# A change to a kernel

A Trainium2 kernel in Tile. Each change is traced through the code before it is run; then its result is given, and at the end why.

## The inputs

The reference program's inputs, by name, type and shape:

~~~text
x: float32 [8, 256, 320]
ctx_2048: float32 [8, 256, 512]
fside_S_0: float32 [256]
L0_xattn_Wq: float32 [320, 320]
L0_xattn_Wk: float32 [320, 512]
L0_xattn_Wv: float32 [320, 512]
L0_xattn_Wk_ip: float32 [320, 512]
L0_xattn_Wv_ip: float32 [320, 512]
L0_xattn_Wo: float32 [320, 320]
L0_xattn_bo: float32 [320]
L1_xattn_W_q: float32 [320, 320]
L1_xattn_W_k: float32 [512, 320]
L1_xattn_W_v: float32 [512, 320]
L1_xattn_W_k_ip: float32 [512, 320]
L1_xattn_W_v_ip: float32 [512, 320]
L1_xattn_W_out: float32 [320, 320]
L1_xattn_b_out: float32 [320]
~~~

## The kernel

This version passes the check below.

~~~python
from contextlib import ExitStack
import concourse.bass as bass
import concourse.tile as tile
from concourse import mybir
from concourse.masks import make_identity
from concourse._compat import with_exitstack
F32 = mybir.dt.float32
AF = mybir.ActivationFunctionType
ALU = mybir.AluOpType
AX = mybir.AxisListType
P = 128
B, S, C = 8, 256, 320
T, E = 256, 512
H, D = 20, 16
NE = E // P
CH = (0, 128, 192)
NC = len(CH)
QUADS = [(m, [8 * m + 2 * j + i for j in range(4)], i) for m in range(2) for i in range(2)]
QUADS += [(2, [16, 18, 17, 19], 2)]
NQ = len(QUADS)
NH = S // P
NPAIR = H // 2
HP = P // 2
QP = P // 4
TXT0 = 77
TXT1 = 252
NIP = T - TXT1
TC1 = TXT1 // 2
SCALE = 0.25
SEM_SCALE = 0.5
EPS2 = 1e-24
WV = D + NIP
W1 = WV + TC1
W2 = WV + TXT1
SHIFT = NQ + 1
@with_exitstack
def kernel_body(
    ctx: ExitStack,
    tc: tile.TileContext,
    x: bass.AP,
    xT: bass.AP,
    enc: bass.AP,
    encT: bass.AP,
    mask: bass.AP,
    WqT: bass.AP,
    WkT: bass.AP,
    WvT: bass.AP,
    WkipT: bass.AP,
    WvipT: bass.AP,
    WoT: bass.AP,
    bo: bass.AP,
    Wq1: bass.AP,
    Wk1: bass.AP,
    Wv1: bass.AP,
    Wkip1: bass.AP,
    Wvip1: bass.AP,
    Wo1: bass.AP,
    bo1: bass.AP,
    out: bass.AP,
):
    nc = tc.nc
    ET = mybir.EngineType
    ctx.enter_context(
        tc.manual_schedule(engines={ET.PE, ET.DVE, ET.Activation, ET.Pool})
    )
    const = ctx.enter_context(tc.tile_pool(name="const", bufs=1))
    io = ctx.enter_context(tc.tile_pool(name="io", bufs=2))
    bp = ctx.enter_context(tc.tile_pool(name="bp", bufs=2))
    work = ctx.enter_context(tc.tile_pool(name="work", bufs=3))
    small = ctx.enter_context(tc.tile_pool(name="small", bufs=2))
    PS = bass.MemoryType.PSUM
    ps_sc = ctx.enter_context(tc.tile_pool(name="ps_sc", bufs=1, space=PS))
    ps_mm = ctx.enter_context(tc.tile_pool(name="ps_mm", bufs=2, space=PS))
    ps_y = ctx.enter_context(tc.tile_pool(name="ps_y", bufs=2, space=PS))
    def mm_tile(name):
        return ps_mm.tile([P, 512], F32, tag="mm", name=name)
    def bc(ap, shape):
        return ap.to_broadcast(shape)
    def twice(*ts):
        for t in ts:
            nc.gpsimd.tensor_copy(t[:, :, C:], t[:, :, C - HP : C])
    def new_c(name, again=0):
        t = const.tile([P, NC, C + again], F32, tag=name, name=name)
        nc.gpsimd.memset(t[0:64, 2, :], 0.0)
        return t
    def new_e(name, pool=const, tag=None, again=0):
        return pool.tile([P, NE, C + again], F32, tag=tag or name, name=name)
    def load_c(t, w, eng):
        eng.dma_start(out=t[:, 0:2, 0:C], in_=w[0:256, :].rearrange("(m p) c -> p m c", p=P))
        eng.dma_start(out=t[64:128, 2, 0:C], in_=w[256:320, :])
    def load_e(t, w, eng):
        n = min(C, t.shape[2])
        eng.dma_start(out=t[:, :, 0:n], in_=w[:, 0:n].rearrange("(k p) c -> p k c", p=P))
    def load_part(t, at, w, c0, c1, eng):
        eng.dma_start(
            out=t[:, :, at : at + c1 - c0], in_=w[:, c0:c1].rearrange("(k p) c -> p k c", p=P)
        )
    def load_xT(b, eng):
        t = io.tile([P, NC, S], F32, tag="xT", name=f"xT_{b}", bufs=1)
        eng.dma_start(out=t[:, 0:2, :], in_=xT[b, 0:256, :].rearrange("(m p) s -> p m s", p=P))
        eng.dma_start(out=t[:, 2, :], in_=xT[b, CH[2] :, :])
        bat[b]["xT"] = t
    def load_encT(b, eng):
        t = io.tile([P, NE, T], F32, tag="encT", name=f"encT_{b}")
        eng.dma_start(out=t, in_=encT[b].rearrange("(k p) t -> p k t", p=P))
        bat[b]["encT"] = t
    def load_resid(b):
        r = bat[b]
        r["x"] = io.tile([P, NH, C], F32, tag="x", name=f"x_{b}", bufs=1)
        nc.sync.dma_start(out=r["x"], in_=x[b].rearrange("(n p) c -> p n c", p=P))
        for half in range(NH):
            nc.gpsimd.tensor_tensor(r["x"][:, half, :], r["x"][:, half, :], bo_b, ALU.add)
    bat = [{} for _ in range(B)]
    load_xT(0, nc.sync)
    load_encT(0, nc.sync)
    wq, wq1 = new_c("wq", HP), new_c("wq1", HP)
    wo, wo1 = new_c("wo"), new_c("wo1")
    wk, wkip = [
        [const.tile([P, NE, n], F32, tag=f"{name}{n}", name=f"{name}{n}") for n in (P, C + HP - P)]
        for name in ("wk", "wkip")
    ]
    wk1 = const.tile([P, NE, C - HP], F32, tag="wk1", name="wk1")
    wv, wvip, wv1 = new_e("wv"), new_e("wvip"), new_e("wv1", again=NIP)
    wkip1, wvip1 = new_e("wkip1", bp, "gv0", HP), new_e("wvip1", bp, "gv1")
    bo_b = const.tile([P, C], F32, tag="bo_b", name="bo_b")
    bo1_b = const.tile([P, C], F32, tag="bo1_b", name="bo1_b")
    load_c(wq, WqT, nc.scalar)
    load_part(wk[0], 0, WkT, 0, P, nc.scalar)
    load_part(wkip[0], 0, WkipT, 0, P, nc.scalar)
    load_e(wv, WvT, nc.sync)
    load_e(wvip, WvipT, nc.sync)
    for w, given in ((wk, WkT), (wkip, WkipT)):
        load_part(w[1], 0, given, P, C, nc.sync)
        load_part(w[1], C - P, Wk1, C - HP, C, nc.sync)
    zeros = work.tile([P, S], F32, tag="qz", name="zeros", bufs=2)
    nc.vector.memset(zeros, 0.0)
    ps = mm_tile("zeros")
    for i in range(4):
        nc.tensor.matmul(ps[:, :S], zeros[:, :P], zeros, start=True, stop=True)
    one = small.tile([P, 1], F32, tag="one", name="one", bufs=1)
    nc.vector.memset(one, 0.0)
    nc.scalar.activation(one, one, AF.Exp)
    ident = const.tile([P, P], F32, tag="ident", name="ident")
    make_identity(nc, ident)
    def band(t, parts, n, step):
        nc.gpsimd.memset(t, 1.0)
        nc.gpsimd.affine_select(
            out=t, in_=t, compare_op=ALU.is_ge, fill=0.0, base=0,
            pattern=[[-step, n]], channel_multiplier=1,
        )
        nc.gpsimd.affine_select(
            out=t, in_=t, compare_op=ALU.is_ge, fill=0.0, base=step - 1,
            pattern=[[step, n]], channel_multiplier=-1,
        )
    head_m = const.tile([P, 8], F32, tag="head_m", name="head_m")
    band(head_m, P, 8, D)
    quad_m = const.tile([P, 3], F32, tag="quad_m", name="quad_m")
    nc.vector.tensor_reduce(
        quad_m[:, 0:2], head_m.rearrange("p (j i) -> p i j", i=2), AX.X, ALU.add
    )
    nc.vector.tensor_tensor(quad_m[:, 2:3], head_m[:, 0:1], head_m[:, 2:3], ALU.add)
    for j in (5, 7):
        nc.vector.tensor_tensor(quad_m[:, 2:3], quad_m[:, 2:3], head_m[:, j : j + 1], ALU.add)
    tok_m = const.tile([P, 2], F32, tag="tok_m", name="tok_m")
    nc.gpsimd.memset(tok_m, 1.0)
    nc.gpsimd.affine_select(
        out=tok_m[:, 0:1], in_=tok_m[:, 0:1], compare_op=ALU.is_ge, fill=0.0,
        base=TXT0 - 1, pattern=[[0, 1]], channel_multiplier=-1,
    )
    nc.gpsimd.affine_select(
        out=tok_m[:, 1:2], in_=tok_m[:, 1:2], compare_op=ALU.is_ge, fill=0.0,
        base=-TXT0, pattern=[[0, 1]], channel_multiplier=1,
    )
    hn_m = const.tile([H * NIP, H], F32, tag="hn_m", name="hn_m")
    band(hn_m, H * NIP, H, NIP)
    def columns(w, k, m):
        if isinstance(w, list):
            w, m = (w[0], 0) if m == 0 else (w[1], m - 1)
        return w[:, k, m * P : (m + 1) * P]
    twice(wq)
    NB = B * NIP
    ipnT = const.tile([P, NE, NB], F32, tag="ipnT", name="ipnT")
    kipA = const.tile([P, NC, NB], F32, tag="kipA", name="kipA")
    vipA = const.tile([NB, C], F32, tag="vipA", name="vipA")
    ip = {}
    def ip_squares(_):
        ip["n"] = work.tile([NB, E], F32, tag="et1", name="ip_n", bufs=2)
        ip["rn"] = small.tile([NB, 1], F32, tag="ip_rn", name="ip_rn", bufs=1)
        nc.vector.tensor_tensor_reduce(
            ip["n"], ip_sb, ip_sb, op0=ALU.mult, op1=ALU.add,
            scale=1.0, scalar=0.0, accum_out=ip["rn"],
        )
        nc.vector.tensor_scalar_max(ip["rn"], ip["rn"], EPS2)
    def ip_norm(_):
        nc.scalar.activation(ip["rn"], ip["rn"], AF.Sqrt)
        nc.vector.reciprocal(ip["rn"], ip["rn"])
        nc.vector.tensor_scalar_mul(ip["n"], ip_sb, ip["rn"])
    def ip_T(_):
        ip["T"] = work.tile([P, NE, NB], F32, tag="aT", name="ipT", bufs=2)
        ps = mm_tile("ps_ipT")
        for i, src in enumerate((ip_sb, ip["n"])):
            for k in range(NE):
                nc.tensor.transpose(
                    ps[:, (i * NE + k) * NB : (i * NE + k + 1) * NB],
                    src[:, k * P : (k + 1) * P],
                    ident[:NB, :NB],
                )
        for i, dst in enumerate((ip["T"], ipnT)):
            nc.vector.tensor_copy(
                dst.rearrange("p k n -> p (k n)"), ps[:, i * NE * NB : (i + 1) * NE * NB]
            )
    def ip_k(m):
        ps = mm_tile(f"ps_kip_{m}")
        for k in range(NE):
            nc.tensor.matmul(
                ps[:, :NB],
                columns(wkip1, k, m),
                ip["T"][:, k, :],
                start=(k == 0),
                stop=(k == NE - 1),
            )
        nc.vector.tensor_copy(kipA[:, m, :], ps[:, :NB])
    def ip_v(_):
        ps = mm_tile("ps_vip")
        project_rows(ps[:NB, :C], lambda k: ip["T"][:, k, :], wvip1)
        nc.vector.tensor_copy(vipA, ps[:NB, :C])
    def project_q(dst, src, w, ms, name):
        ps = mm_tile(f"{name}_{ms[0]}")
        for n, m in enumerate(ms):
            for i in range(NC):
                nc.tensor.matmul(
                    ps[:, n * S : (n + 1) * S],
                    columns(w, i, m),
                    src[:, i, :],
                    start=(i == 0),
                    stop=(i == NC - 1),
                )
        nc.scalar.mul(
            dst[:, ms[0] : ms[-1] + 1, :].rearrange("p m s -> p (m s)"),
            ps[:, : len(ms) * S],
            SCALE,
        )
    def project_k(parts, m, name):
        ps = mm_tile(f"{name}_{m}")
        for w, t0, t1, rhs in parts:
            for k in range(NE):
                nc.tensor.matmul(
                    ps[:, t0:t1],
                    columns(w, k, m),
                    rhs(k),
                    start=(k == 0),
                    stop=(k == NE - 1),
                )
        return ps
    def project_rows(ps, lhsT, w):
        for k in range(NE):
            nc.tensor.matmul(ps, lhsT(k), w[:, k, :], start=(k == 0), stop=(k == NE - 1))
    def transposed(src, dst, name):
        ps = mm_tile(f"{name}_ps")
        for m, c0 in enumerate(CH):
            nc.tensor.transpose(ps[:, m * P : (m + 1) * P], src[:, c0 : c0 + P], ident)
        nc.vector.tensor_copy(dst, ps[:, : NC * P].rearrange("p (m s) -> p m s", m=NC))
    def project_out(aT, w, resid, dst, name):
        ps = mm_tile(f"{name}_o")
        for m in range(NC):
            nc.tensor.matmul(
                ps[:, :C], aT[:, m, :], w[:, m, :], start=(m == 0), stop=(m == NC - 1)
            )
        nc.vector.tensor_tensor(dst, ps[:, :C], resid, ALU.add)
    def attn_T(attn, name):
        aT = work.tile([P, NC, P], F32, tag="aT", name=f"{name}_aT", bufs=2)
        transposed(attn, aT, f"{name}_aT")
        return aT
    def masked_q(qT, u, name):
        m, _, i = QUADS[u]
        qz = work.tile([P, S], F32, tag="qz", name=f"{name}_qz", bufs=2)
        nc.gpsimd.tensor_scalar_mul(qz, qT[:, m, :], quad_m[:, i : i + 1])
        return qz
    def scores(qz, kT, u, name):
        sc = [ps_sc.tile([P, NH, T], F32, tag=f"sc{j}", name=f"{name}_{j}") for j in range(4)]
        for half in range(NH):
            for j in range(4):
                rows = slice(j * QP, (j + 1) * QP)
                nc.tensor.matmul(
                    sc[j][:, half, :],
                    qz[rows, half * P : (half + 1) * P],
                    kT(j)[rows, :],
                    start=True,
                    stop=True,
                )
        return sc
    def unit(layer, b, g, sc, home):
        name = f"{layer}_{b}_{g}"
        nmx = (P, 2, NH, 2) if layer == 0 else (P, 2, NH)
        def pairs(pool, shape, tag, bufs):
            return [
                pool.tile(list(shape), F32, tag=tag, name=f"{tag}_{name}_{x}", bufs=bufs)
                for x in range(2)
            ]
        return {
            "b": b,
            "g": g,
            "sc": sc,
            "nmx": pairs(small, nmx, f"nmx{layer}", 4),
            "e": pairs(work, (P, 2, NH, T), f"e{home}", 2 + home),
            "et": pairs(work, (P, 2, 2, NH, P), f"et{home}", 2),
        }
    def transposed_probs(u, j, tn, t0, copy=None):
        x, i = divmod(j, 2)
        ps = u["sc"][j][:tn].rearrange("p n t -> p (n t)")
        v = ps.rearrange("p (c n s) -> p c n s", c=2, n=NH)
        for c in range(2):
            for half in range(NH):
                nc.tensor.transpose(
                    v[:, c, half, :],
                    u["e"][x][:, i, half, t0 + c * tn : t0 + (c + 1) * tn],
                    ident,
                )
        copy = copy or (nc.vector.tensor_copy if j < 3 else nc.scalar.copy)
        copy(u["et"][x][:tn, i].rearrange("p c n s -> p (c n s)"), ps)
    q0 = const.tile([P, NC, S], F32, tag="q0", name="q0")
    k0 = const.tile([P, NC, T], F32, tag="k0", name="k0")
    v0 = [const.tile([P, 2, H, 2, D], F32, tag=f"v0_{i}", name=f"v0_{i}") for i in range(2)]
    for t in v0:
        nc.gpsimd.memset(t[:, 1, :, 0, :], 0.0)
    q1 = const.tile([P, NC, S], F32, tag="q1", name="q1")
    W_K1 = T + TC1 + NIP
    k1 = const.tile([P, 2, W_K1], F32, tag="k1", name="k1")
    k1c = [const.tile([P, W_K1], F32, tag=f"k1c_{i}", name=f"k1c_{i}") for i in range(2)]
    def l0_q(b, ms):
        project_q(q0, bat[b]["xT"], wq, ms, f"q0_{b}")
    kt = const.tile([P, NC, TXT0], F32, tag="kt", name="kt")
    def load_texts(b):
        t = io.tile([P, NE, 2, TXT0], F32, tag="texts", name=f"texts_{b}", bufs=1)
        for i in range(2):
            nc.sync.dma_start(
                out=t[:, :, i, :],
                in_=encT[b + 1 - i].rearrange("(k p) t -> p k t", p=P)[:, :, :TXT0],
            )
        bat[b]["texts"] = t
    def l0_k(b, m):
        encT_b = bat[b]["encT"]
        two, kept = b >= 2 and b % 2 == 0, b >= 2 and b % 2 == 1
        ip = lambda k: encT_b[:, k, TXT0:T]
        if two:
            t0 = TXT0
            text = bat[b]["texts"]
            parts = [
                (wk, 0, 2 * TXT0, lambda k: text[:, k, :, :].rearrange("p i t -> p (i t)")),
                (wkip, 2 * TXT0, TXT0 + T, ip),
            ]
        elif kept:
            t0 = -TXT0
            parts = [(wkip, 0, T - TXT0, ip)]
        else:
            t0 = 0
            parts = [(wk, 0, TXT0, lambda k: encT_b[:, k, :TXT0]), (wkip, TXT0, T, ip)]
        ps = project_k(parts, m, f"k0_{b}")
        first = TXT0 if kept else 0
        low, high, kc = slice(0, HP), slice(HP, P), k1c[b % 2]
        if m < 2:
            nc.scalar.copy(k0[:, m, first:T], ps[:, t0 + first : t0 + T])
            if kept:
                nc.gpsimd.tensor_copy(k0[:, m, :TXT0], kt[:, m, :])
        else:
            for rows in (low, high):
                nc.scalar.copy(k0[rows, m, first:T], ps[low, t0 + first : t0 + T])
                if kept:
                    nc.scalar.copy(k0[rows, m, :TXT0], kt[low, m, :])
            for rows in (low, high):
                nc.scalar.copy(kc[rows, NIP + first : T], ps[high, t0 + first : t0 + TXT1])
                if kept:
                    nc.scalar.copy(kc[rows, NIP : NIP + TXT0], kt[high, m, :])
        if two:
            nc.scalar.copy(kt[:, m, :], ps[:, :TXT0])
    def l0_v(b, i):
        ps = mm_tile(f"v0_{b}_{i}")
        cols = slice(0, P) if i < 2 else slice(P, T)
        project_rows(ps[:, :C], lambda k: bat[b]["encT"][:, k, cols], wv if i == 0 else wvip)
        v = ps[:, :C].rearrange("p (h d) -> p h d", d=D)
        if i < 2:
            nc.scalar.mul(v0[b % 2][:, 0, :, i, :], v, tok_m[:, i : i + 1])
        else:
            nc.scalar.copy(v0[b % 2][:, 1, :, 1, :], v)
    SPAN0 = ((0, TXT0), (TXT0, T))
    def l0_begin(b, g):
        u = unit(0, b, g, scores(qz[0], lambda j: k0[:, QUADS[g][0], :], g, f"sc0_{b}_{g}"), 0)
        u["den"] = small.tile([P, NH, 4, 2], F32, tag="den0", name=f"den0_{b}_{g}")
        return u
    def l0_max(u, x):
        for j in range(2):
            for a, (t0, t1) in enumerate(SPAN0):
                nc.vector.tensor_reduce(
                    u["nmx"][x][:, j, :, a],
                    u["sc"][2 * x + j][:, :, t0:t1],
                    AX.X,
                    ALU.max,
                    negate=True,
                )
    def l0_exp(u, x):
        for j in range(2):
            for half in range(NH):
                for a, (t0, t1) in enumerate(SPAN0):
                    nc.scalar.activation(
                        u["e"][x][:, j, half, t0:t1],
                        u["sc"][2 * x + j][:, half, t0:t1],
                        AF.Exp,
                        bias=u["nmx"][x][:, j, half, a : a + 1],
                        accum_out=u["den"][:, half, 2 * x + j, a : a + 1],
                    )
    def l0_transposed(u, j):
        transposed_probs(u, j, P, 0)
    def l0_values(u):
        name = f"{u['b']}_{u['g']}"
        o = ps_y.tile([P, S], F32, tag="y", name=f"oT_{name}")
        heads = QUADS[u["g"]][1]
        for c in range(2):
            for j, h in enumerate(heads):
                nc.tensor.matmul(
                    o[j * QP : (j + 1) * QP, :],
                    v0[u["b"] % 2][:, c, h, :, :].rearrange("p a d -> p (a d)"),
                    u["et"][j // 2][:, j % 2, c, :, :].rearrange("p n s -> p (n s)"),
                    start=(c == 0),
                    stop=(c == 1),
                )
        u["rden"] = small.tile([P, NH, 4, 2], F32, tag="rden0", name=f"rden0_{name}")
        nc.vector.reciprocal(u["rden"], u["den"])
        u["o"] = work.tile([P, S], F32, tag="oT", name=f"oT_sb_{name}", bufs=1)
        nc.scalar.copy(u["o"], o)
    def l0_attn(u):
        r = bat[u["b"]]
        m, _, i = QUADS[u["g"]]
        name = f"{u['b']}_{u['g']}"
        if u["g"] == 0:
            r["attn"] = work.tile([P, NH, C], F32, tag="attn0", name=f"attn0_{name}", bufs=1)
        ps = ps_y.tile([P, S], F32, tag="y", name=f"o0_{name}")
        for half in range(NH):
            nc.tensor.transpose(
                ps[:, half * P : (half + 1) * P], u["o"][:, half * P : (half + 1) * P], ident
            )
        rden = u["rden"]
        o = work.tile([P, NH, 4, 2, D], F32, tag="o0", name=f"o0_sb_{name}", bufs=1)
        nc.vector.tensor_tensor(
            o.rearrange("p n j a d -> p (n j a) d"),
            ps.rearrange("p (x d) -> p x d", d=D),
            bc(rden.rearrange("p n j a -> p (n j a)").unsqueeze(2), [P, NH * 8, D]),
            ALU.mult,
        )
        for half in range(NH):
            at = r["attn"][:, half, m * P : min(m * P + P, C)].rearrange(
                "p (j i d) -> p i j d", i=2, d=D
            )
            nc.gpsimd.tensor_tensor(
                at[:, i] if m < 2 else at,
                o[:, half, :, 0, :] if m < 2 else o[:, half, :, 0, :].rearrange("p (i j) d -> p i j d", i=2),
                o[:, half, :, 1, :] if m < 2 else o[:, half, :, 1, :].rearrange("p (i j) d -> p i j d", i=2),
                ALU.add,
            )
    def l0_attn_T(b, half):
        r = bat[b]
        r["aT", half] = attn_T(r["attn"][:, half, :], f"p0_{b}_{half}")
    def l0_out(b, half):
        r = bat[b]
        if half == 0:
            r["x1"] = bp.tile([P, NH, C], F32, tag="x1", name=f"x1_{b}")
        project_out(
            r["aT", half], wo, r["x"][:, half, :], r["x1"][:, half, :], f"p0_{b}_{half}"
        )
    def l1_kip(b, m, k):
        for c0 in (0, T + TC1):
            nc.gpsimd.tensor_copy(k[:, c0 : c0 + NIP], kipA[:, m, b * NIP : (b + 1) * NIP])
    def l1_k(b, m):
        encT_b = bat[b]["encT"]
        ps = project_k([(wk1, 0, TXT1, lambda k: encT_b[:, k, :TXT1])], m, f"k1_{b}")
        nc.scalar.copy(k1[:, m, NIP:T], ps[:, :TXT1])
        nc.scalar.copy(k1[:, m, T : T + TC1], ps[:, :TC1])
        l1_kip(b, m, k1[:, m, :])
        if m == 0:
            kc = k1c[b % 2]
            nc.gpsimd.tensor_copy(kc[:, T : T + TC1], kc[:, NIP : NIP + TC1])
            l1_kip(b, 2, kc)
    def l1_ip(b):
        nc.gpsimd.tensor_copy(wv1[:, :, C:], ipnT[:, :, b * NIP : (b + 1) * NIP])
    def l1_gram(b, c):
        r = bat[b]
        encT_b = r["encT"]
        if c == 0:
            r["gv"] = [
                bp.tile([TC1, NPAIR, w + 2 * WV], F32, tag=f"gv{i}", name=f"gv{i}_{b}")
                for i, w in enumerate((3 * TC1, TC1))
            ]
        gv = r["gv"][c]
        ps = mm_tile(f"g{c}_{b}")
        n = TXT1 - c * TC1
        for k in range(NE):
            nc.tensor.matmul(
                ps[:TC1, :n],
                encT_b[:, k, c * TC1 : (c + 1) * TC1],
                encT_b[:, k, c * TC1 : TXT1],
                start=(k == 0),
                stop=(k == NE - 1),
            )
        blocks = ((TC1, 2.0), (0, 1.0), (TC1, 2.0)) if c == 0 else ((0, 1.0),)
        for i, (t0, f) in enumerate(blocks):
            nc.scalar.mul(
                gv[:, 0, WV + i * TC1 : WV + (i + 1) * TC1], ps[:TC1, t0 : t0 + TC1], f
            )
        n = len(blocks) * TC1
        nc.gpsimd.tensor_copy(
            gv[:, 1:, WV : WV + n],
            bc(gv[:, 0, WV : WV + n].unsqueeze(1), [TC1, NPAIR - 1, n]),
        )
    def l1_v(b, c):
        r = bat[b]
        encT_b, gv = r["encT"], r["gv"][c]
        ps = mm_tile(f"v1_{b}_{c}")
        project_rows(
            ps[:TC1, : C + NIP], lambda k: encT_b[:, k, c * TC1 : (c + 1) * TC1], wv1
        )
        v = ps[:TC1, :C].rearrange("p (g a d) -> p g a d", a=2, d=D)
        for a, c0 in enumerate((0, gv.shape[2] - WV)):
            nc.scalar.copy(gv[:, :, c0 : c0 + D], v[:, :, a, :])
            nc.scalar.copy(
                gv[:, :, c0 + D : c0 + WV],
                bc(ps[:TC1, C : C + NIP].unsqueeze(1), [TC1, NPAIR, NIP]),
            )
    def l1_image(b):
        r = bat[b]
        rows = work.tile([H * NIP, C], F32, tag="attn1", name=f"vip_rows_{b}", bufs=3)
        for n in range(NIP):
            nc.sync.dma_start(
                out=rows[n : H * NIP : NIP, :],
                in_=bc(vipA[b * NIP + n : b * NIP + n + 1, :].unsqueeze(1), [1, H, C]),
            )
        r["vip"] = bp.tile([H * NIP, H, D], F32, tag="vip", name=f"vip_{b}", bufs=1)
        nc.gpsimd.tensor_tensor(
            r["vip"],
            rows.rearrange("p (h d) -> p h d", d=D),
            bc(hn_m.unsqueeze(2), [H * NIP, H, D]),
            ALU.mult,
        )
    def l1_xT(b):
        r = bat[b]
        r["x1T"] = io.tile([P, NC, S], F32, tag="xT", name=f"x1T_{b}", bufs=1)
        for half in range(NH):
            cols = slice(half * P, (half + 1) * P)
            transposed(r["x1"][:, half, :], r["x1T"][:, :, cols], f"x1T_{b}_{half}")
        for half in range(NH):
            nc.gpsimd.tensor_tensor(r["x1"][:, half, :], r["x1"][:, half, :], bo1_b, ALU.add)
    def l1_q(b, ms):
        project_q(q1, bat[b]["x1T"], wq1, ms, f"q1_{b}")
    def is_odd(u):
        return [QUADS[u][1][2 * x] % 2 for x in range(2)]
    def l1_begin(b, g, home):
        r = bat[b]
        if g == 0:
            r["den1"] = small.tile([P, NH, H], F32, tag="den1", name=f"den1_{b}")
            r["n2"] = small.tile([P, NH, H], F32, tag="n2", name=f"n2_{b}")
            r["num1"] = bp.tile([P, NH, H, WV], F32, tag="num1", name=f"num1_{b}")
            r["aip"] = bp.tile([P, NH, H, NIP], F32, tag="aip", name=f"aip_{b}")
        odd = is_odd(g)
        m = QUADS[g][0]
        k = k1[:, m, :] if m < 2 else k1c[b % 2]
        keys = (k[:, W_K1 - T :], k[:, :T])
        u = unit(1, b, g, scores(qz[1], lambda j: keys[odd[j // 2]], g, f"sc1_{b}_{g}"), home)
        u["t0"] = [NIP * o for o in odd]
        return u
    def l1_image_scores(u, x, j, copy):
        h, sc = QUADS[u["g"]][1][2 * x + j], u["sc"][2 * x + j]
        ip = 0 if u["t0"][x] else TXT1
        copy(bat[u["b"]]["aip"][:, :, h, :], sc[:, :, ip : ip + NIP])
    def l1_max(u, x, image=True, heads=range(2)):
        t0 = u["t0"][x]
        for j in heads:
            nc.vector.tensor_reduce(
                u["nmx"][x][:, j, :],
                u["sc"][2 * x + j][:, :, t0 : t0 + TXT1],
                AX.X,
                ALU.max,
                negate=True,
            )
            if image:
                l1_image_scores(u, x, j, nc.vector.tensor_copy)
    def l1_exp(u, x, heads=range(2)):
        t0 = u["t0"][x]
        for j in heads:
            h = QUADS[u["g"]][1][2 * x + j]
            for half in range(NH):
                nc.scalar.activation(
                    u["e"][x][:, j, half, t0 : t0 + TXT1],
                    u["sc"][2 * x + j][:, half, t0 : t0 + TXT1],
                    AF.Exp,
                    bias=u["nmx"][x][:, j, half : half + 1],
                    accum_out=bat[u["b"]]["den1"][:, half, h : h + 1],
                )
    def l1_transposed(u, j, copy=None):
        transposed_probs(u, j, TC1, u["t0"][j // 2], copy)
    def l1_values(u, j, halves=range(NH), copy=nc.vector.tensor_copy):
        r = bat[u["b"]]
        h = QUADS[u["g"]][1][j]
        g, odd = divmod(h, 2)
        et, gv, t0 = u["et"][j // 2][:TC1, j % 2], r["gv"], u["t0"][j // 2]
        full, part, into = slice(0, W2), slice(0, W1), slice(0, W1)
        v0, g0 = 0, WV
        if odd:
            full, part, into = slice(W1, W1 + W2), slice(WV, WV + W1), slice(TC1, W2)
            v0, g0 = TXT1, 0
        for half in halves:
            y = ps_y.tile([P, W2], F32, tag="y", name=f"y_{u['b']}_{half}_{h}")
            nc.tensor.matmul(
                y, et[:, 1 - odd, half, :], gv[0][:, g, full], start=True, stop=False
            )
            nc.tensor.matmul(
                y[:, into], et[:, odd, half, :], gv[1][:, g, part], start=False, stop=True
            )
            e = u["e"][j // 2][:, j % 2, half, t0 : t0 + TXT1]
            nc.vector.tensor_tensor_reduce(
                e, y[:, g0 : g0 + TXT1], e, op0=ALU.mult, op1=ALU.add,
                scale=1.0, scalar=0.0, accum_out=r["n2"][:, half, h : h + 1],
            )
            copy(r["num1"][:, half, h, :], y[:, v0 : v0 + WV])
    ALL = slice(0, H)
    def by_head(r, name, b):
        if name not in r:
            r[name] = small.tile([P, NH, H], F32, tag=name, name=f"{name}_{b}", bufs=1)
        return r[name]
    def by_n(t):
        n = t.shape[2]
        return bc(t.unsqueeze(3), [P, NH, n, NIP])
    def l1_den(b, hs=ALL):
        r = bat[b]
        den = r["den1"][:, :, hs]
        nc.vector.reciprocal(by_head(r, "rden1", b)[:, :, hs], den)
        nc.vector.tensor_tensor(by_head(r, "nrm", b)[:, :, hs], den, den, ALU.mult)
    def table(func):
        one = small.tile([P, 1], F32, tag="one", name="one", bufs=1)
        nc.scalar.activation(one, msk[:, 0:1], func)
    def l1_norm(b, hs=ALL):
        r = bat[b]
        n2 = r["n2"][:, :, hs]
        nrm = by_head(r, "nrm", b)[:, :, hs]
        nc.vector.scalar_tensor_tensor(nrm, nrm, EPS2, n2, ALU.mult, ALU.max)
        nc.scalar.activation(nrm, nrm, AF.Sqrt, scale=1.0 / SEM_SCALE**2)
        table(AF.Exp)
    def l1_fused(b, hs=ALL, eng=nc.gpsimd):
        r = bat[b]
        nrm = r["nrm"][:, :, hs]
        nc.vector.reciprocal(nrm, nrm)
        if "fus" not in r:
            r["fus"] = small.tile([P, NH, H, NIP], F32, tag="fus", name=f"fus_{b}", bufs=1)
        fus = r["fus"][:, :, hs, :]
        eng.tensor_tensor(fus, r["num1"][:, :, hs, D:], by_n(nrm), ALU.mult)
        eng.tensor_tensor(fus, fus, r["aip"][:, :, hs, :], ALU.add)
    def l1_fused_exp(b, hs=ALL, eng=nc.gpsimd):
        r = bat[b]
        fus, mx = r["fus"][:, :, hs, :], by_head(r, "mx", b)[:, :, hs]
        nc.vector.tensor_reduce(mx, fus, AX.X, ALU.max)
        eng.tensor_tensor(fus, fus, by_n(mx), ALU.subtract)
        f2 = fus.rearrange("p n h k -> p n (h k)")
        nc.scalar.activation(f2, f2, AF.Exp)
    def l1_probs(b, hs=ALL, eng=nc.gpsimd):
        r = bat[b]
        fus, g = r["fus"][:, :, hs, :], by_head(r, "gip", b)
        nc.vector.tensor_reduce(g[:, :, hs], fus, AX.X, ALU.add)
        nc.vector.reciprocal(g[:, :, hs], g[:, :, hs])
        for half in range(NH):
            eng.tensor_scalar_mul(g[:, half, hs], g[:, half, hs], msk[:, half : half + 1])
        eng.tensor_tensor(fus, fus, by_n(g[:, :, hs]), ALU.mult)
    def l1_text(b, hs=ALL):
        r = bat[b]
        if "attn1" not in r:
            r["attn1"] = [
                work.tile([P, C], F32, tag="attn1", name=f"attn1_{b}_{half}", bufs=3)
                for half in range(NH)
            ]
        for half in range(NH):
            nc.gpsimd.tensor_tensor(
                r["attn1"][half].rearrange("p (h d) -> p h d", d=D)[:, hs, :],
                r["num1"][:, half, hs, 0:D],
                bc(r["rden1"][:, half, hs].unsqueeze(2), [P, hs.stop - hs.start, D]),
                ALU.mult,
            )
    def l1_probs_T(b, hs=ALL, ps=None, shared=False):
        r = bat[b]
        rows = hs.stop * NIP
        if ps is None:
            ps = mm_tile(f"pT_{b}")
        for half in range(NH):
            nc.tensor.transpose(
                ps[:rows, half * P : (half + 1) * P],
                r["fus"][:, half, : hs.stop, :].rearrange("p h k -> p (h k)"),
                ident,
            )
        if "pT" not in r:
            r["pT"] = small.tile([H * NIP, NH * P], F32, tag="pT", name=f"pT_sb_{b}", bufs=1)
        if shared:
            for copy, cols in ((nc.vector.tensor_copy, slice(0, P)), (nc.scalar.copy, slice(P, 2 * P))):
                copy(r["pT"][:rows, cols], ps[:rows, cols])
        else:
            nc.vector.tensor_copy(r["pT"][:rows], ps[:rows, : NH * P])
    def l1_attn(b):
        r = bat[b]
        o = []
        for half in range(NH):
            o.append(mm_tile(f"ipo_{b}_{half}")[:, :C])
            nc.tensor.matmul(
                o[half],
                r["pT"][:, half * P : (half + 1) * P],
                r["vip"].rearrange("p h d -> p (h d)"),
                start=True,
                stop=True,
            )
        for half in range(NH):
            attn = r["attn1"][half]
            nc.vector.tensor_tensor(attn, attn, o[half], ALU.add)
    def l1_attn_T(b, half):
        r = bat[b]
        r["aT1", half] = attn_T(r["attn1"][half], f"p1_{b}_{half}")
    def l1_out(b, half):
        r = bat[b]
        osb = work.tile([P, C], F32, tag="attn1", name=f"osb_{b}_{half}", bufs=3)
        project_out(r["aT1", half], wo1, r["x1"][:, half, :], osb, f"p1_{b}_{half}")
        nc.sync.dma_start(out=out[b, half * P : (half + 1) * P, :], in_=osb)
    def l1_end(b, u):
        r = bat[b]
        first, last = slice(0, 16), slice(16, H)
        def tile(j, name):
            return ps_sc.tile([P, NH * S], F32, tag=f"sc{j}", name=f"end_{name}")
        def values(j, copy):
            for half in range(NH):
                l1_values(u, j, (half,), copy)
        def chunk(t, m):
            return t[:, CH[m] : CH[m] + P]
        def text(ps, ms):
            for i, m in enumerate(ms):
                for half in range(NH):
                    c0 = i * S + half * P
                    nc.tensor.matmul(
                        ps[:, c0 : c0 + P], chunk(r["attn1"][half], m), ident,
                        start=i == half == 0, stop=False,
                    )
        def image(ps, ms, hs):
            rows = hs.stop * NIP
            vip = r["vip"].rearrange("p h d -> p (h d)")[:rows]
            for i, m in enumerate(ms):
                nc.tensor.matmul(
                    ps[:, i * S : (i + 1) * S], chunk(vip, m), r["pT"][:rows],
                    start=False, stop=m == ms[-1],
                )
        def keep(ps, ms):
            n = len(ms)
            v = ps[:, : n * S].rearrange("p (m n s) -> p m n s", m=n, n=NH)
            for half, copy in enumerate((nc.vector.tensor_copy, nc.scalar.copy)):
                copy(aT[half][:, ms[0] : ms[0] + n, :], v[:, :, half, :])
        def project(half, m):
            nc.tensor.matmul(
                o[half][:, :C], aT[half][:, m, :], wo1[:, m, :], start=(m == 0), stop=(m == 2)
            )
        aT = [
            work.tile([P, NC, P], F32, tag="aT", name=f"end_aT_{half}", bufs=2)
            for half in range(NH)
        ]
        o = [tile(2 + half, f"o_{half}") for half in range(NH)]
        l1_norm(b, first)
        l1_text(b, first)
        values(0, nc.vector.tensor_copy)
        l1_fused(b, first)
        values(1, nc.vector.tensor_copy)
        l1_fused_exp(b, first)
        table(AF.Sqrt)
        values(2, nc.scalar.copy)
        l1_probs(b, first)
        values(3, nc.scalar.copy)
        l1_norm(b, last)
        l1_text(b, last)
        l1_probs_T(b, first, tile(1, "pT"))
        l1_fused(b, last, nc.vector)
        l1_fused_exp(b, last, nc.vector)
        sums = tile(0, "aT")
        text(sums, (0, 1))
        image(sums, (0, 1), first)
        keep(sums, (0, 1))
        sums = mm_tile("end_aT2")
        text(sums, (2,))
        l1_probs(b, last, nc.vector)
        project(0, 0)
        project(0, 1)
        project(1, 0)
        l1_probs_T(b, last, tile(1, "pT2"), True)
        project(1, 1)
        image(sums, (2,), last)
        keep(sums, (2,))
        for half, eng in enumerate((nc.sync, nc.scalar)):
            project(half, 2)
            osb = work.tile([P, C], F32, tag="attn1", name=f"osb_{b}_{half}", bufs=3)
            nc.vector.tensor_tensor(osb, o[half][:, :C], r["x1"][:, half, :], ALU.add)
            eng.dma_start(out=out[b, half * P : (half + 1) * P, :], in_=osb)
    msk = const.tile([P, NH], F32, tag="msk", name="msk")
    ip_sb = bp.tile([NB, E], F32, tag="num1", name="ip_sb")
    def load_late():
        load_e(wk1, Wk1, nc.gpsimd)
        load_e(wkip1, Wkip1, nc.gpsimd)
        load_e(wvip1, Wvip1, nc.gpsimd)
        for b in range(B):
            nc.gpsimd.dma_start(out=ip_sb[b * NIP : (b + 1) * NIP, :], in_=enc[b, TXT1:T, :])
        nc.gpsimd.dma_start(out=bo_b, in_=bo.partition_broadcast(P))
        load_e(wv1, Wv1, nc.gpsimd)
        load_c(wo, WoT, nc.gpsimd)
        load_c(wq1, Wq1, nc.gpsimd)
        load_c(wo1, Wo1, nc.gpsimd)
        nc.gpsimd.dma_start(out=bo1_b, in_=bo1.partition_broadcast(P))
        nc.gpsimd.dma_start(
            out=msk, in_=mask.rearrange("(n p) -> p n", p=P), allow_slow_non_contiguous=True
        )
    def fillers(n, place):
        b, s = divmod(n, NQ)
        ahead, now, last, old = b + 1, b, b - 1, b - 2
        plan = {
            (0, 0): [(l0_v, now, 2)],
            (0, 1): [(l0_q, now, (2,))],
            (0, 2): [(l0_attn_T, last, 0), (l1_image, old)],
            (0, 3): [(l0_attn_T, last, 1), (l0_out, last, 0), (l0_out, last, 1)],
            (0, 4): [(l1_k, last, 0)],
            (0, 5): [(l1_xT, last)],
            (0, 6): [(l1_q, last, (0, 1))],
            (1, 0): [(l0_k, now, 1)],
            (1, 1): [(l1_q, last, (2,))],
            (1, 4): [(l1_k, last, 1)],
            (1, 5): [(l1_ip, now), (l1_gram, now, 0)],
            (2, 0): [(l1_v, now, 0)],
            (2, 1): [(l1_gram, now, 1), (l1_den, old), (l1_norm, old)],
            (2, 2): [(l0_k, now, 2)],
            (2, 4): [(l0_v, ahead, 0), (l1_fused, old)],
            (2, 6): [(l1_fused_exp, old)],
            (3, 0): [(l1_v, now, 1)],
            (3, 3): [(l1_probs, old)],
            (3, 4): [(l0_q, ahead, (0, 1))],
            (3, 5): [(l1_probs_T, old), (l1_text, old), (l0_v, ahead, 1)],
            (4, 0): [(l0_k, ahead, 0)],
            (4, 1): [(l1_attn, old)],
            (4, 2): [(l1_attn_T, old, 0)],
            (4, 3): [(l1_attn_T, old, 1)],
            (4, 4): [(l1_out, old, 0)],
            (4, 5): [(l1_out, old, 1)],
        }
        if n <= NQ + 2:
            plan = (
                {
                    0: [(l0_v, 0, 0), (l0_v, 0, 1)],
                    1: [(l0_v, 0, 2)],
                },
                {
                    0: [(l0_k, 0, 1)],
                    1: [(l0_k, 0, 2)],
                    2: [(l0_q, 0, (2,))],
                },
                {
                    0: [(l1_gram, 0, 0), (l0_v, 1, 0)],
                    1: [(l0_k, 1, 0), (ip_squares, 0)],
                    2: [(ip_norm, 0)],
                },
                {
                    0: [(l0_v, 1, 1), (l0_q, 1, (0, 1))],
                    1: [(ip_T, 0), (l0_v, 1, 2)],
                    2: [(ip_v, 0)],
                },
                {
                    0: [(l1_ip, 0), (l1_v, 0, 0), (l1_v, 0, 1)],
                    1: [(ip_k, 0), (l1_gram, 0, 1)],
                    2: [(ip_k, 1)],
                },
                {
                    0: [(l0_k, 1, 1), (ip_k, 2), (l0_q, 1, (2,))],
                    1: [(l1_k, 0, 0)],
                    2: [(l0_attn_T, 0, 0), (l0_attn_T, 0, 1), (l0_out, 0, 0), (l0_out, 0, 1)],
                    5: [(l1_xT, 0)],
                    6: [(l1_q, 0, (0, 1))],
                },
                {
                    0: [(l1_k, 0, 1)],
                    1: [(l1_q, 0, (2,))],
                    2: [(l0_k, 1, 2)],
                    4: [(l1_ip, 1), (l1_gram, 1, 0)],
                    5: [(l1_gram, 1, 1)],
                },
                {
                    0: [(l1_v, 1, 0)],
                    4: [(l0_v, 2, 0)],
                },
            )[n]
            plan = {(s, at): f for at, f in plan.items()}
        for f, at, *args in plan.get((s, place), ()):
            if 0 <= at < B:
                f(at, *args)
    N0 = B * NQ
    def queries(layer, n):
        n -= SHIFT * layer
        if not 0 <= n < N0:
            return None
        b, g = divmod(n, NQ)
        return masked_q((q0, q1)[layer], g, f"sc{layer}_{b}_{g}")
    def part(f, u, *args):
        if u is not None:
            f(u, *args)
    def begin1(n):
        if qz[1] is None:
            return None
        return l1_begin(*divmod(n - SHIFT, NQ), 1 if n < N0 else n % 2)
    def both_layers(n, u, v1):
        u0 = l0_begin(*divmod(n, NQ))
        for pair in range(2):
            l0_max(u0, pair)
        l0_exp(u0, 0)
        late = n > NQ and n % NQ == 3
        if late:
            l0_exp(u0, 1)
        fillers(n, 0)
        if not late:
            l0_exp(u0, 1)
        part(l1_values, v1, 0, (0,))
        l0_transposed(u0, 0)
        part(l1_values, v1, 0, (1,))
        l0_transposed(u0, 1)
        part(l0_attn, u)
        fillers(n, 1)
        part(l1_values, v1, 1, (0,))
        l0_transposed(u0, 2)
        part(l1_values, v1, 1, (1,))
        l0_transposed(u0, 3)
        fillers(n, 2)
        part(l1_values, v1, 2)
        qz[1] = queries(1, n)
        qz[0] = queries(0, n + 1)
        fillers(n, 3)
        u1 = begin1(n)
        for pair in range(2):
            part(l1_max, u1, pair)
        part(l1_exp, u1, 0)
        fillers(n, 4)
        part(l1_exp, u1, 1)
        part(l1_values, v1, 3, (0,))
        part(l1_transposed, u1, 0)
        part(l1_transposed, u1, 1)
        fillers(n, 5)
        part(l1_values, v1, 3, (1,))
        part(l1_transposed, u1, 2)
        part(l1_transposed, u1, 3)
        fillers(n, 6)
        l0_values(u0)
        return u0, u1
    def layer_1(n, u, v1):
        fillers(n, 0)
        fillers(n, 1)
        part(l0_attn, u)
        u1 = begin1(n)
        if (n + 1 - SHIFT) % NQ:
            qz[1] = queries(1, n + 1)
        for pair in range(2):
            for j, copy in ((0, nc.vector.tensor_copy), (1, nc.scalar.copy)):
                l1_max(u1, pair, False, (j,))
                l1_exp(u1, pair, (j,))
                l1_values(v1, pair, (j,), copy)
            fillers(n, 2 + pair)
        for head in range(4):
            l1_image_scores(u1, head // 2, head % 2, nc.scalar.copy)
        fillers(n, 4)
        for pair in range(2):
            for head in (2 * pair, 2 * pair + 1):
                l1_transposed(u1, head, nc.scalar.copy)
            if n == N0 + SHIFT - 1 and pair:
                l1_den(B - 1)
            part(l1_values, v1, 2 + pair)
            fillers(n, 5 + pair)
        return None, u1
    l0_q(0, (0, 1))
    l0_k(0, 0)
    qz = [queries(0, 0), None]
    before = (None, None)
    for n in range(N0 + SHIFT):
        b, s = divmod(n, NQ)
        if s == 1 and 0 < b < B:
            load_resid(b)
        if s == (2 if b else 1) and b + 1 < B:
            load_encT(b + 1, nc.sync if b else nc.scalar)
        if s == 3 and b % 2 and b + 1 < B:
            load_texts(b + 1)
        if s == (3 if b else 2) and b + 1 < B:
            load_xT(b + 1, nc.sync if b else nc.scalar)
        before = (both_layers if n < N0 else layer_1)(n, *before)
        if n + 1 == N0 or n >= N0 and (n + 1 - SHIFT) % NQ == 0:
            qz[1] = queries(1, n + 1)
        if n == 0:
            load_late()
            twice(wkip1, wq1)
            load_resid(0)
    l1_end(B - 1, before[1])
_OUTS = [((B, S, C), "float32")]
def kernel(**inputs):
    import numpy as _np
    import concourse.bacc as _bacc
    import concourse.tile as _tile
    from concourse import mybir as _mybir
    from concourse.bass_utils import run_bass_kernel_spmd as _run
    def get(name):
        return _np.asarray(inputs[name])
    x, enc = get("x"), get("ctx_2048")
    given = {
        "x": x,
        "xT": x.transpose(0, 2, 1),
        "enc": enc,
        "encT": enc.transpose(0, 2, 1),
        "mask": get("fside_S_0"),
        "WqT": get("L0_xattn_Wq").T,
        "WkT": get("L0_xattn_Wk").T,
        "WvT": get("L0_xattn_Wv").T,
        "WkipT": get("L0_xattn_Wk_ip").T,
        "WvipT": get("L0_xattn_Wv_ip").T,
        "WoT": get("L0_xattn_Wo").T,
        "bo": get("L0_xattn_bo"),
        "Wq1": get("L1_xattn_W_q"),
        "Wk1": get("L1_xattn_W_k"),
        "Wv1": get("L1_xattn_W_v"),
        "Wkip1": get("L1_xattn_W_k_ip"),
        "Wvip1": get("L1_xattn_W_v_ip"),
        "Wo1": get("L1_xattn_W_out"),
        "bo1": get("L1_xattn_b_out"),
    }
    nc = _bacc.Bacc("TRN2", target_bir_lowering=False, num_devices=1)
    arrays, args = {}, []
    for name, a in given.items():
        a = _np.ascontiguousarray(a)
        arrays[f"in_{name}_dram"] = a
        args.append(
            nc.dram_tensor(
                f"in_{name}_dram", a.shape, _mybir.dt.from_np(a.dtype), kind="ExternalInput"
            ).ap()
        )
    for i, (shape, dtype) in enumerate(_OUTS):
        dt = _mybir.dt.from_np(_np.dtype(dtype))
        args.append(nc.dram_tensor(f"out_{i}_dram", shape, dt, kind="ExternalOutput").ap())
    with _tile.TileContext(nc) as tc:
        kernel_body(tc, *args)
    r = _run(nc, [arrays], core_ids=[0])
    got = tuple(r.results[0][f"out_{i}_dram"] for i in range(len(_OUTS)))
    return got[0]
~~~

## The check

Each version is built for the chip and then run in the instruction-level simulator with its race detector on. The run must end, and the outputs must be finite and agree with the reference within bounds. A version can fail by a data race, a semaphore race, a deadlock, NaN or inf, wrong values, a read of memory that it has not written, or a refusal by the build. The simulator fills memory that was never written with NaN and refuses most reads of bytes that still belong to an earlier tile. Tile gives a tile its slot at its first write; tiles of one tag take their slots in the order in which the code first writes them, while other ready work may be reordered; a deadlock over slots is found when the kernel is built.

## Change 1, to the kernel above

~~~diff
--- before.py
+++ after.py
@@ -889,6 +889,23 @@
                 },
             )[n]
             plan = {(s, at): f for at, f in plan.items()}
+        if b % 2 == 0 and b >= 2 and ahead < B:
+            plan[3, 4] = [(l0_q, ahead, (0,))]
+            plan[4, 0] = [(l0_q, ahead, (1,)), (l0_k, ahead, 0)]
+        if (b, s) == (1, 4):
+            plan[4, 4] = [(l0_v, ahead, 2)]
+        if (b, s) == (2, 0):
+            plan[0, 0], plan[0, 1] = plan[0, 1], []
+        if b == B - 1:
+            plan[2, 1] = [(l1_den, old), (l1_norm, old)]
+            plan[2, 2] = []
+            plan[2, 4] = [(l1_gram, now, 1), (l1_fused, old)]
+            plan[3, 0] = [(l0_k, now, 2)]
+            plan[3, 4] = [(l1_k, now, 0)]
+            plan[4, 0] = [(l1_v, now, 1)]
+        if b == B:
+            plan[0, 4] = [(l1_k, last, 1)]
+            plan[1, 4] = []
         for f, at, *args in plan.get((s, place), ()):
             if 0 <= at < B:
                 f(at, *args)
@@ -911,7 +928,7 @@
         for pair in range(2):
             l0_max(u0, pair)
         l0_exp(u0, 0)
-        late = n > NQ and n % NQ == 3
+        late = n > NQ and n % NQ == (3 if n < N0 - NQ else 4)
         if late:
             l0_exp(u0, 1)
         fillers(n, 0)
~~~

### Trace

1. Hunks in order, with NQ=5, N0=40, SHIFT=6.
- For b in {2,4,6}, `plan[3, 4]` keeps only q0 chunk 0. `plan[4, 0]` gains q0 chunk 1 ahead of `l0_k(ahead, 0)`. Touches q0, xT and tag "mm".
- At (1,4), n=9, `plan[4, 4]` becomes `l0_v(2, 2)`. Touches v0[0], encT of 2 and "mm".
- At (2,0), n=10, place 0 becomes `l0_q(2, (2,))` and place 1 is empty.
- For b=7 (n=35..39): gram 1 moves from place (2,1) to (2,4), `l0_k(7, 2)` from (2,2) to (3,0), and `l1_v(7, 1)` from (3,0) to (4,0). `l1_k(7, 0)` is placed at (3,4). Touches gv1, k0, k1c[1], k1.
- For b=8: place (0,4) becomes `l1_k(7, 1)` and (1,4) is emptied.
- `late` applies at s=4 instead of s=3 for n>=35.

2. Is the plan dictionary the right one when the edits apply? The special table replaces `plan` only for `n <= NQ + 2`, which is n<=7. The edits act at n=9, 10, 10..34 for even b, 35..39 and 40..44, so all of them see the general table. In `plan[0, 0], plan[0, 1] = plan[0, 1], []` the right side is evaluated first, so place 0 holds `(l0_q, now, (2,))`. No key is missing, because every key read exists in the general table.

3. Does q0 chunk 1 arrive late or overwrite live data? Take b=2. xT of 3 is loaded when s==3 (n=13); chunk 0 is projected at n=13 place 4, and chunk 1 at n=14 place 0. Quads 2 and 3 use m=1. `qz[0] = queries(0, n + 1)` reads chunk 1 of batch 2 last at n=12 (g=3). Batch 3 reads it first at n=16 (g=2). The write at n=14 lies between. Chunk 0 is read for g=0 at n=14, after place 2, and was written at n=13. The last trip is b=6: writes at n=33 and n=34, with the same spacing.

4. Is a one-element `ms` legal in `project_q`? With ms=(1,) the destination is `dst[:, 1:2, :]`, giving 256 columns, and the source is `ps[:, : 1 * S]`, also 256. `columns(wq, i, 1)` takes 128:256 of 384 columns. The matmul groups are three matmuls, start at i=0 and stop at i=2. The shapes agree.

5. Tag "xT" has one slot shared by xT and x1T. Could the later read of xT block a first write in a cycle? In code order, x1T(last) is written at (0,5) and last read by `l1_q(last, (2,))` at (1,1). xT(ahead) is then loaded at s=3, read at (3,4), (4,0) and next (0,1) or, for batch 2, (0,0). The next x1T is written at (0,5). Each first write still follows the last use of the previous tile, and each manually scheduled engine follows code order. No cycle.

6. `l0_v(2, 2)` at n=9: is encT of 2 present, and is v0[0] free? `if s == (2 if b else 1)` loads encT(2) at n=7. It takes the slot of encT(0), whose last readers are `l1_k(0, 0)` at n=5 and `l1_k(0, 1)` at n=6. v0[0] is read by `l0_values` of batch 0, last at n=4, and batch 1 uses v0[1]. The write covers `[:, 1, :, 1, :]`; the companion zeros `[:, 1, :, 0, :]` are untouched. The other halves of batch 2 come from n=7 place 4 (special table) and n=8 place 5. The batch 2 reader is n=10's `l0_values`, after all three.

7. At n=10 the removed `l0_v(2, 2)` is the one moved to n=9, and the old `l1_out(-1, 0)` entry that it displaces fails `0 <= at < B` anyway. q0 chunk 2 is written at n=10 place 0; its previous read was for g=4 of batch 1 at n=8, and its next read is at n=13.

8. For b=7, `l0_k(7, 2)` runs at n=38 place 0. Does the reader come later? k0 chunk 2 is read by `l0_begin` for g=4 at n=39; batch 6 read it at n=34. As an odd batch it takes `kept`, reading `kt[:, 2]`, which batch 6 wrote at n=32 and no later even batch rewrites. It also writes k1c[1], which batch 5 g=4 read at n=35. Batch 6 g=4, at n=40, reads k1c[0]. Clear on both sides.

9. `l1_k(7, 0)` at n=38 place 4 runs `nc.gpsimd.tensor_copy(kc[:, T : T + TC1], kc[:, NIP : NIP + TC1])`, so k1c[1] must already hold batch 7. Step 8's call is at place 0 of the same n, earlier in code, and Tile tracks the dependency. Is k1[:, 0] still wanted? Batch 6 g=0 and g=1 run at n=36 and n=37; at n=38 g=2 reads m=1. Batch 7 g=0 reads at n=41. The overwrite is one unit after the last reader.

10. `l1_k(7, 1)` at n=40 place 4: k1[:, 1] was last read by batch 6 g=3 in `begin1(39)`. At n=40 g=4 reads k1c[0]. Batch 7 g=2 reads at n=43. Each of the two chunks is computed once: the old b=8 (0,4) entry for chunk 0 is replaced and (1,4) emptied. encT(7) is never displaced, as no batch 8 is loaded.

11. gv for batch 7: `l1_gram(7, 0)` at n=36 place 5 creates both tiles, and gram 1 first writes gv1_7 at n=37 place 4. Two slots mean gv1_5's slot is taken; batch 5 units begin at n=31..35 and their values end at n=36. `l1_v(7, 1)` at n=39 writes the v columns. It needs the image columns of wv1, set by `l1_ip(7)` at n=36 and never replaced, since no batch 8 follows. The first reader is `l1_values` at n=42. Every column of gv1 is thus written before being read.

12. Do the old-batch jobs survive the replaced lists? `l1_den` and `l1_norm` stay at (2,1), `l1_fused` at (2,4). The dropped entries with `ahead`=8 were skipped by the range test already.

13. `late` at n=38 is false: `l0_exp(u0, 1)` now follows `l0_k(7, 2)`. Both `l0_max` calls come before, and the sc tiles stay live until `l0_transposed`. At n=39 the exp moves ahead of `l1_v(7, 1)`. e0 still gets its first writes in the order e[0], e[1], and the previous unit's transposes are earlier in code. The filler uses only "mm", two slots, each evacuated within the same call. No wait turns back on itself, and a bank is never shared by two live tiles.

14. No tile grows or is added, and engines and operands are the existing ones, so there is no space or legality question. Values computed are the same expressions, only moved.

15. Forecast: no fault found. The riskiest new access is `l1_k(7, 0)` at n=38 reading k1c[1], closed by `plan[3, 0] = [(l0_k, now, 2)]` running before `plan[3, 4]`, with k1[:, 0] last read at n=37. The version is expected to pass.

Verdict before the run: it passes the check (chance of passing: 95 in 100).

### Result

The version passed the check. It also gave the right result on a Trainium2 chip.

## Why change 1 passed

A near version deadlocked:

~~~text
DeadlockException: Deadlock detected!
Tile x1T_6_7756 (needed by I-7761, InstTensorCopy from kernel.py::262) is waiting for a slot of tag 'xT' of pool 'io' (bufs=1); all of that tag's slots are held by xT_7_7111.
If the tiles on a line above must be live at the same time, raise bufs= for their tag or give some of them another tag.
  line 1058, in kernel: with _tile.TileContext(nc) as tc:
~~~

From that version to this one:

~~~diff
--- before.py
+++ after.py
@@ -898,7 +898,7 @@
             plan[0, 0], plan[0, 1] = plan[0, 1], []
         if b == B - 1:
-            plan[0, 1] = []
+            plan[2, 1] = [(l1_den, old), (l1_norm, old)]
             plan[2, 2] = []
-            plan[2, 4] = [(l0_q, now, (2,)), (l1_fused, old)]
+            plan[2, 4] = [(l1_gram, now, 1), (l1_fused, old)]
             plan[3, 0] = [(l0_k, now, 2)]
             plan[3, 4] = [(l1_k, now, 0)]
~~~

The risk is tag `"xT"` of pool `io`, which has `bufs=1` and carries both `xT` and `x1T`. Code order must finish every read of `xT_7` before the first write of `x1T_6`.

For b=7, `l1_xT(6)` stands at (0, 5), n=35. The last read of `xT_7` is `l0_q(7, (2,))`. Change 1 edits other b=7 entries but leaves `(0, 1): [(l0_q, now, (2,))]`, so that read comes at n=35, four places earlier, and the slot is free in time.

The near version held `plan[0, 1] = []` and `plan[2, 4] = [(l0_q, now, (2,)), (l1_fused, old)]`. That moved the read to n=37. The first write of `x1T_6`, the `nc.vector.tensor_copy` in `transposed`, was still at n=35. The message matches: `x1T_6_7756`, needed by an `InstTensorCopy`, waits for the slot that `xT_7_7111` holds. VectorE is manually scheduled in code order, so it stops there. TensorE's later `l0_q` stands behind `l1_q(6, (0, 1))` at n=35 place 6, which reads `x1T_6` itself and so waits for that copy. The message names only the slot; this path is read from the code order.

The deciding rule, from the code and the message: with one slot, the old tile's last read must not wait, through the code order of any engine, on the new tile's first write; placing it earlier in the code is the plain way to ensure that.

The trace in hindsight. One detail is false: step 14 says that no tile is added, but `project_q` takes an "mm" tile per call, so splitting `l0_q` for b=2, 4 and 6 adds one "mm" tile each time. The tag keeps its two slots, so the step's conclusion on space stands. Step 5 decided it: it asks whether tag "xT" could close a cycle, lists the reads as (3,4), (4,0) and (0,1) or (0,0) for batch 2, and puts x1T's write at (0,5). That is the fault of the near version, and the b=7 read at (0,1) is unchanged. Step 15 names k1c[1] as riskiest, while the near run shows the slot of "xT" to be the place that broke. The pass settles the slot order of steps 5, 11 and 13. Step 11 treats gv1_7 only; gv0_7 is first written at n=36 place 5, before batch 5's last `l1_values`, and the pass covers that too.

To carry over. When projections are moved between places of a hand-ordered schedule, list for each single-slot tag the old tile's last read and the next tile's first write, and check that every moved read still comes before that write.
